# Kernel inputs kept in one mapping on the shared object, and the ordering wait on the expert accumulator in the mixture-of-experts loop

A Trainium2 kernel in raw Bass, reviewed for correctness before it was run.

## The reference

~~~python
import numpy as np
import jax
import jax.numpy as jnp
def _softmax(x, axis=-1):
    return jax.nn.softmax(x, axis=axis)
def _gelu(x):
    return jax.nn.gelu(x, approximate=True)
def _silu(x):
    return jax.nn.silu(x)
def _sigmoid(x):
    return jax.nn.sigmoid(x)
def _layernorm(x, axis=-1, eps=1e-05):
    m = jnp.mean(x, axis=axis, keepdims=True)
    v = jnp.var(x, axis=axis, keepdims=True)
    return (x - m) / jnp.sqrt(v + eps)
def _scatter_add(tgt, idx, src, axis=0):
    return tgt.at[idx].add(src)
def _segment_sum(src, seg, n):
    return jax.ops.segment_sum(src, seg, n)
kernel_name = 'mk_macaron_d2_jaxref_r8_4e11c7'
def setup_inputs(seed: int=0):
    np.random.seed(seed)
    _w = jnp.asarray
    def _L0_attn_setup():
        import jax, jax.numpy as jnp
        import numpy as np
        HIDDEN = 512
        N_HEADS = 32
        N_KV = 8
        HEAD_DIM = HIDDEN // N_HEADS
        Q_PER_KV = N_HEADS // N_KV
        SEQ = 256
        ROPE_BASE = 1000000.0
        POS_SCALE = 1.0
        SM_SCALE = 1.0 / HEAD_DIM
        BLOCK = 64
        LOCAL_BLOCKS = 16
        VERT_STRIDE = 8
        def _blocksparse_mask(seq_len):
            nb = seq_len // BLOCK
            qb = np.arange(nb)[:, None]
            kb = np.arange(nb)[None, :]
            bmask = (kb <= qb) & ((qb - kb < LOCAL_BLOCKS) | ((kb + 1) % VERT_STRIDE == 0))
            emask = np.kron(bmask, np.ones((BLOCK, BLOCK), dtype=bool))
            i = np.arange(seq_len)
            emask &= i[:, None] >= i[None, :]
            return jnp.asarray(emask)
        def _rope(x, cos, sin):
            x1, x2 = jnp.split(x, 2, axis=-1)
            rot = jnp.concatenate([-x2, x1], axis=-1)
            return x * cos[None, :, None, :] + rot * sin[None, :, None, :]
        key = jax.random.key(seed)
        k1, k2, k3, k4, k5 = jax.random.split(key, 5)
        qkv_out = (N_HEADS + 2 * N_KV) * HEAD_DIM
        return {'hidden_states': jax.random.normal(k1, (1, SEQ, HIDDEN), dtype=jnp.float32), 'w_qkv': jax.random.normal(k2, (qkv_out, HIDDEN), dtype=jnp.float32) * 0.02, 'b_qkv': jnp.zeros((qkv_out,), dtype=jnp.float32), 'w_dense': jax.random.normal(k3, (HIDDEN, HIDDEN), dtype=jnp.float32) * 0.02, 'b_dense': jnp.zeros((HIDDEN,), dtype=jnp.float32)}
    _L0_attn_in = _L0_attn_setup()
    def _L0_ffn_setup():
        import jax, jax.numpy as jnp
        import numpy as np
        H = 512
        I = 256
        E = 16
        TOPK = 4
        SI = 256
        key = jax.random.key(seed)
        ks = jax.random.split(key, 9)
        s = 0.02
        return {'hidden_states': jax.random.normal(ks[0], (2, 256, H), dtype=jnp.float32), 'gate_w': jax.random.normal(ks[1], (E, H), dtype=jnp.float32) * s, 'bias': jnp.zeros((E,), dtype=jnp.float32), 'Wg': jax.random.normal(ks[2], (E, I, H), dtype=jnp.float32) * s, 'Wu': jax.random.normal(ks[3], (E, I, H), dtype=jnp.float32) * s, 'Wd': jax.random.normal(ks[4], (E, H, I), dtype=jnp.float32) * s, 'Sg': jax.random.normal(ks[5], (SI, H), dtype=jnp.float32) * s, 'Su': jax.random.normal(ks[6], (SI, H), dtype=jnp.float32) * s, 'Sd': jax.random.normal(ks[7], (H, SI), dtype=jnp.float32) * s}
    _L0_ffn_in = _L0_ffn_setup()
    def _L1_attn_setup():
        import jax, jax.numpy as jnp
        import numpy as np
        H = 512
        D = H // 4
        key = jax.random.key(seed)
        k1, k2, k3, k4, k5 = jax.random.split(key, 5)
        x = jax.random.normal(k1, (4, 512, H), dtype=jnp.float32)
        s_in = 1.0 / np.sqrt(H)
        Wqkv = jax.random.normal(k2, (H, 3 * D), dtype=jnp.float32) * s_in
        bqkv = jax.random.normal(k3, (3 * D,), dtype=jnp.float32) * 0.01
        Wo = jax.random.normal(k4, (D, H), dtype=jnp.float32) * (1.0 / np.sqrt(D))
        bo = jax.random.normal(k5, (H,), dtype=jnp.float32) * 0.01
        return {'x': x, 'Wqkv': Wqkv, 'bqkv': bqkv, 'Wo': Wo, 'bo': bo}
    _L1_attn_in = _L1_attn_setup()
    def _L1_ffn_setup():
        import jax, jax.numpy as jnp
        import numpy as np
        B, L, H, Dh, M = (4, 256, 16, 32, 128)
        D = H * Dh
        key = jax.random.key(seed)
        kx, ku, kd, kp = jax.random.split(key, 4)
        x = jax.random.normal(kx, (B, L, D), dtype=jnp.float32)
        up = jax.random.normal(ku, (H, Dh, M), dtype=jnp.float32)
        down = jax.random.normal(kd, (H, M, Dh), dtype=jnp.float32)
        perm = jax.random.permutation(kp, D)
        return {'x': x, 'up': up, 'down': down, 'perm': perm}
    _L1_ffn_in = _L1_ffn_setup()
    _d = {'L0_attn_hidden_states': _L0_attn_in['hidden_states'], 'L0_attn_w_qkv': _L0_attn_in['w_qkv'], 'L0_attn_b_qkv': _L0_attn_in['b_qkv'], 'L0_attn_w_dense': _L0_attn_in['w_dense'], 'L0_attn_b_dense': _L0_attn_in['b_dense'], 'L0_ffn_gate_w': _L0_ffn_in['gate_w'], 'L0_ffn_bias': _L0_ffn_in['bias'], 'L0_ffn_Wg': _L0_ffn_in['Wg'], 'L0_ffn_Wu': _L0_ffn_in['Wu'], 'L0_ffn_Wd': _L0_ffn_in['Wd'], 'L0_ffn_Sg': _L0_ffn_in['Sg'], 'L0_ffn_Su': _L0_ffn_in['Su'], 'L0_ffn_Sd': _L0_ffn_in['Sd'], 'L1_attn_Wqkv': _L1_attn_in['Wqkv'], 'L1_attn_bqkv': _L1_attn_in['bqkv'], 'L1_attn_Wo': _L1_attn_in['Wo'], 'L1_attn_bo': _L1_attn_in['bo'], 'L1_ffn_up': _L1_ffn_in['up'], 'L1_ffn_down': _L1_ffn_in['down'], 'L1_ffn_perm': _L1_ffn_in['perm']}
    _x0 = _d['L0_attn_hidden_states']
    _d['L0_attn_hidden_states'] = jax.random.normal(jax.random.fold_in(jax.random.key(seed), 1), (1, 1024, 512), dtype=_x0.dtype)
    del _x0
    return _d
def reference(L0_attn_hidden_states, L0_attn_w_qkv, L0_attn_b_qkv, L0_attn_w_dense, L0_attn_b_dense, L0_ffn_gate_w, L0_ffn_bias, L0_ffn_Wg, L0_ffn_Wu, L0_ffn_Wd, L0_ffn_Sg, L0_ffn_Su, L0_ffn_Sd, L1_attn_Wqkv, L1_attn_bqkv, L1_attn_Wo, L1_attn_bo, L1_ffn_up, L1_ffn_down, L1_ffn_perm):
    def _L0_attn_ref(hidden_states, w_qkv, b_qkv, w_dense, b_dense):
        import jax, jax.numpy as jnp
        import numpy as np
        HIDDEN = 512
        N_HEADS = 32
        N_KV = 8
        HEAD_DIM = HIDDEN // N_HEADS
        Q_PER_KV = N_HEADS // N_KV
        SEQ = 256
        ROPE_BASE = 1000000.0
        POS_SCALE = 1.0
        SM_SCALE = 1.0 / HEAD_DIM
        BLOCK = 64
        LOCAL_BLOCKS = 16
        VERT_STRIDE = 8
        def _blocksparse_mask(seq_len):
            nb = seq_len // BLOCK
            qb = np.arange(nb)[:, None]
            kb = np.arange(nb)[None, :]
            bmask = (kb <= qb) & ((qb - kb < LOCAL_BLOCKS) | ((kb + 1) % VERT_STRIDE == 0))
            emask = np.kron(bmask, np.ones((BLOCK, BLOCK), dtype=bool))
            i = np.arange(seq_len)
            emask &= i[:, None] >= i[None, :]
            return jnp.asarray(emask)
        def _rope(x, cos, sin):
            x1, x2 = jnp.split(x, 2, axis=-1)
            rot = jnp.concatenate([-x2, x1], axis=-1)
            return x * cos[None, :, None, :] + rot * sin[None, :, None, :]
        B, S, _ = hidden_states.shape
        qkv = jnp.einsum('bsh,oh->bso', hidden_states, w_qkv) + b_qkv
        qkv = qkv.reshape(B, S, N_KV, Q_PER_KV + 2, HEAD_DIM)
        q = qkv[:, :, :, :Q_PER_KV].reshape(B, S, N_HEADS, HEAD_DIM)
        k = qkv[:, :, :, Q_PER_KV]
        v = qkv[:, :, :, Q_PER_KV + 1]
        inv_freq = 1.0 / ROPE_BASE ** (jnp.arange(0, HEAD_DIM, 2, dtype=jnp.float32) / HEAD_DIM)
        t = jnp.arange(S, dtype=jnp.float32) * POS_SCALE
        freqs = jnp.outer(t, inv_freq)
        emb = jnp.concatenate([freqs, freqs], axis=-1)
        cos, sin = (jnp.cos(emb), jnp.sin(emb))
        q = _rope(q, cos, sin)
        k = _rope(k, cos, sin)
        k = jnp.repeat(k, Q_PER_KV, axis=2)
        v = jnp.repeat(v, Q_PER_KV, axis=2)
        mask = _blocksparse_mask(S)
        scores = jnp.einsum('bqhd,bkhd->bhqk', q, k) * SM_SCALE
        scores = jnp.where(mask[None, None], scores, jnp.finfo(scores.dtype).min)
        probs = jax.nn.softmax(scores, axis=-1)
        ctx = jnp.einsum('bhqk,bkhd->bqhd', probs, v).reshape(B, S, HIDDEN)
        out = jnp.einsum('bsh,oh->bso', ctx, w_dense) + b_dense
        return out
    def _L0_ffn_ref(hidden_states, gate_w, bias, Wg, Wu, Wd, Sg, Su, Sd):
        import jax, jax.numpy as jnp
        import numpy as np
        H = 512
        I = 256
        E = 16
        TOPK = 4
        SI = 256
        orig_shape = hidden_states.shape
        x = hidden_states.reshape(-1, orig_shape[-1])
        scores = jax.nn.sigmoid(x @ gate_w.T) + bias
        topk_w, topk_idx = jax.lax.top_k(scores, TOPK)
        topk_w = topk_w / (jnp.sum(topk_w, axis=-1, keepdims=True) + 1e-20)
        cw = jnp.sum(jax.nn.one_hot(topk_idx, E, dtype=x.dtype) * topk_w[..., None], axis=1)
        g = jnp.einsum('th,eih->eti', x, Wg)
        u = jnp.einsum('th,eih->eti', x, Wu)
        z = jax.nn.silu(g) * u
        zw = z * cw.T[:, :, None]
        out = jnp.einsum('eti,ehi->th', zw, Wd)
        out = out + jax.nn.silu(x @ Sg.T) * (x @ Su.T) @ Sd.T
        return out.reshape(orig_shape)
    def _L1_attn_ref(x, Wqkv, bqkv, Wo, bo):
        import jax, jax.numpy as jnp
        import numpy as np
        H = 512
        D = H // 4
        B, S, C = x.shape
        d = C // 4
        qkv = jnp.einsum('bsc,cf->bsf', x, Wqkv) + bqkv
        qkv = qkv.reshape(B, S, 3, d)
        q, k, v = (qkv[:, :, 0], qkv[:, :, 1], qkv[:, :, 2])
        scale = 1.0 / jnp.sqrt(jnp.float32(d)).astype(x.dtype)
        attn = jnp.einsum('bqd,bkd->bqk', q, k) * scale
        attn = jax.nn.softmax(attn, axis=-1)
        out = jnp.einsum('bqk,bkd->bqd', attn, v)
        return jnp.einsum('bqd,dc->bqc', out, Wo) + bo
    def _L1_ffn_ref(x, up, down, perm):
        import jax, jax.numpy as jnp
        import numpy as np
        B, L, H, Dh, M = (4, 256, 16, 32, 128)
        D = H * Dh
        b, l, Dm = x.shape
        h, d = (up.shape[0], up.shape[1])
        unperm = jnp.argsort(perm)
        t = x.reshape(b * l, Dm)
        t = t[:, perm]
        t = t.reshape(b * l, h, d)
        t = jnp.einsum('bhd,hdm->bhm', t, up)
        t = jax.nn.gelu(t, approximate=False)
        t = jnp.einsum('bhm,hmd->bhd', t, down)
        t = t.reshape(b * l, h * d)
        t = t[:, unperm]
        out = t.reshape(b, l, Dm)
        return out
    x = L0_attn_hidden_states
    x = x + 0.5 * _L0_ffn_ref(_layernorm(x, axis=-1), L0_ffn_gate_w, L0_ffn_bias, L0_ffn_Wg, L0_ffn_Wu, L0_ffn_Wd, L0_ffn_Sg, L0_ffn_Su, L0_ffn_Sd)
    x = x + _L0_attn_ref(_layernorm(x, axis=-1), L0_attn_w_qkv, L0_attn_b_qkv, L0_attn_w_dense, L0_attn_b_dense)
    x = x + 0.5 * _L0_ffn_ref(_layernorm(x, axis=-1), L0_ffn_gate_w, L0_ffn_bias, L0_ffn_Wg, L0_ffn_Wu, L0_ffn_Wd, L0_ffn_Sg, L0_ffn_Su, L0_ffn_Sd)
    x = x + 0.5 * _L1_ffn_ref(_layernorm(x, axis=-1), L1_ffn_up, L1_ffn_down, L1_ffn_perm)
    x = x + _L1_attn_ref(_layernorm(x, axis=-1), L1_attn_Wqkv, L1_attn_bqkv, L1_attn_Wo, L1_attn_bo)
    x = x + 0.5 * _L1_ffn_ref(_layernorm(x, axis=-1), L1_ffn_up, L1_ffn_down, L1_ffn_perm)
    return x
_drawn_inputs = setup_inputs
def setup_inputs(seed=0):
    import zlib
    import numpy as np
    out = dict(_drawn_inputs(seed))
    spreads = {'L0_attn_b_qkv': (0.0, 0.1), 'L0_attn_b_dense': (0.0, 0.1), 'L0_ffn_bias': (0.0, 0.616)}
    factors = {'L0_attn_w_qkv': 3.731,
     'L0_ffn_gate_w': 5.002,
     'L0_ffn_Wg': 3.767,
     'L0_ffn_Wu': 3.732,
     'L0_ffn_Wd': 3.71,
     'L1_attn_bqkv': 64.0,
     'L1_attn_bo': 64.0}
    for name, (base, spread) in spreads.items():
        noise = np.random.default_rng([zlib.crc32(name.encode()), seed]).standard_normal(out[name].shape)
        drawn = base * np.exp(spread * noise) if base else spread * noise
        out[name] = jnp.asarray(drawn.astype(out[name].dtype))
    for name, factor in factors.items():
        out[name] = (out[name] * factor).astype(out[name].dtype)
    return out
~~~

## The kernel before

This version passed the check below.

Parts that the change does not touch are left out, as marked.

~~~python
from contextlib import ExitStack
import concourse.bass as bass
from concourse import mybir
ALU = mybir.AluOpType
ACT = mybir.ActivationFunctionType
AX = mybir.AxisListType
F32 = mybir.dt.float32
F32R = mybir.dt.float32r
BF16 = mybir.dt.bfloat16
I32 = mybir.dt.int32
P = 128
S = 1024
H = 512
T = S // P
KT = H // P
CH = 512
NCH = S // CH
EPS = 1e-5
E = 16
TOPK = 4
NE = E + 1
FI = 256
IT = FI // P
GU_COLS = KT * 2 * FI
W_COLS = GU_COLS + IT * H
class Shared:
    def semaphore(self, name):
        self.taken.append(self.nc.alloc_semaphore(name=name))
        return self.taken[-1]
    def release(self):
# ... lines 31 to 35 left out
        for s in self.taken:
            self.nc.release_semaphore(s)
# ... lines 38 to 90 left out
def moe_layer(m, name):
    nc = m.nc
    with ExitStack() as ctx:
        def sb(what, shape, dt=F32):
            return ctx.enter_context(nc.sbuf_tensor(f"{name}_{what}", shape, dt))
        def pb(what, shape, dt=F32):
            return ctx.enter_context(nc.psum_tensor(f"{name}_{what}", shape, dt))
        def sem(what):
            return m.semaphore(f"{name}_{what}")
# ... lines 100 to 106 left out
        gate_bias = sb("gate_bias", [E, 1])
        tie = sb("tie", [P, E * E])
        score_t = sb("score_t", [E, S])
        score_tb = sb("score_tb", [E, S])
# ... lines 111 to 126 left out
        nm = NormSems(sem)
        gate_in, gate_w = sem("gate_in"), sem("gate_w")
        raw_in = [sem(f"raw_in{s}") for s in range(2)]
        w_hi_done, w_ready = sem("w_hi_done"), sem("w_ready")
        logits_done, sig_done, score_b, score_turned, score_done = (
            sem("logits_done"), sem("sig_done"), sem("score_b"), sem("score_turned"), sem("score_done"))
        compared, tied, route, init_done = sem("compared"), sem("tied"), sem("route"), sem("init_done")
        gu_done, silu_done, z_done = sem("gu_done"), sem("silu_done"), sem("z_done")
        zt_done, zt_hi_done, zt_lo_done = sem("zt_done"), sem("zt_hi_done"), sem("zt_lo_done")
        y_done, acc_done, x_done = sem("y_done"), sem("acc_done"), sem("x_done")
        def gu_w(w, k):
            return w[:, k * 2 * FI:(k + 1) * 2 * FI]
        def down_w(w, i):
            return w[:, GU_COLS + i * H:GU_COLS + (i + 1) * H]
        block = ctx.enter_context(nc.Block())
        @block.sync
        def _(sp):
            sp.dma_start(gate_raw[:, :, :], m.gate_w).then_inc(gate_in, 16)
            sp.dma_start(gate_bias[:, :], m.gate_bias).then_inc(gate_in, 16)
            sp.dma_start(tie[:, :], m.tie).then_inc(gate_in, 16)
            def load(slot, e):
                sp.dma_start(raw[slot][:, 0:GU_COLS], m.w_gu[e]).then_inc(raw_in[slot], 16)
                sp.dma_start(raw[slot][:, GU_COLS:W_COLS], m.w_down[e]).then_inc(raw_in[slot], 16)
            load(0, 0)
            with sp.Fori(0, E // 2) as i:
                sp.wait_ge(w_ready, i * 2 + 1)
                load(1, i * 2 + 1)
                load(0, i * 2 + 2)
        @block.gpsimd
        def _(pool):
            def split(slot, uses, e):
                pool.wait_ge(raw_in[slot], uses * 32 + 32)
                nc.gpsimd.tensor_tensor(w_hi[slot][:, :], raw[slot][:, :], m.zero[:, 0:1].broadcast_to([P, W_COLS]),
                                        ALU.add).then_inc(w_hi_done, 1)
                pool.wait_ge(w_hi_done, e + 1)
                nc.gpsimd.tensor_tensor(w_lo[slot][:, :], raw[slot][:, :], w_hi[slot][:, :].bitcast(F32),
                                        ALU.subtract).then_inc(w_ready, 1)
            rstd_gpsimd(m, pool, nm)
            split(0, 0, 0)
            pool.wait_ge(gate_in, 48)
            nc.gpsimd.tensor_copy(gate_hi[:, :, :], gate_raw[:, :, :]).then_inc(gate_w, 1)
            pool.wait_ge(gate_w, 1)
            nc.gpsimd.tensor_tensor(gate_lo[:, :, :], gate_raw[:, :, :], gate_hi[:, :, :].bitcast(F32),
                                    ALU.subtract).then_inc(gate_w, 1)
            pool.wait_ge(sig_done, NCH)
            nc.gpsimd.tensor_scalar(score_tb[:, :], score_t[:, :], gate_bias[:, 0:1], None, ALU.add).then_inc(score_b, 1)
            first = tie[:, :].rearrange("p (a b) -> p a b", a=E).unsqueeze(1).broadcast_to([P, T, E, E])
            pool.wait_ge(compared, 2)
            nc.gpsimd.tensor_tensor(equal[:, :, :, :], equal[:, :, :, :], first, ALU.mult).then_inc(tied, 1)
# ... lines 176 to 183 left out
        def _(pe):
            def turn_z(b, s):
# ... lines 186 to 188 left out
                last.then_inc(zt_done, 1)
            def gate_up(s, slot, t):
                product(nc, gu[s][:, :], [(m.xt_hi[:, k, t * P:(t + 1) * P], m.xt_lo[:, k, t * P:(t + 1) * P],
                                           gu_w(w_hi[slot], k), gu_w(w_lo[slot], k)) for k in range(KT)]).then_inc(gu_done, 1)
            def down(b, s, slot):
                pe.wait_ge(zt_lo_done, b + 1)
                last = product(nc, y[s][:, :], [(zt_hi[s][:, j * P:(j + 1) * P], zt_lo[s][:, j * P:(j + 1) * P],
# ... lines 196 to 199 left out
            pe.wait_ge(nm.xt_lo, T)
            pe.wait_ge(gate_w, 2)
            for c in range(NCH):
                cols = slice(c * CH, (c + 1) * CH)
# ... lines 204 to 206 left out
            for t in range(T):
# ... lines 208 to 216 left out
                if t >= 1:
                    if t >= 3:
                        pe.wait_ge(acc_done, t - 2)
                    down(t - 1, (t - 1) % 2, 0)
            with pe.Fori(0, E // 2) as i:
                for half in range(2):
                    slot = 1 - half
                    pe.wait_ge(w_ready, i * 2 + half + 2)
                    for t in range(T):
                        b = i * (2 * T) + ((1 + half) * T + t)
                        turn_z(b - 1, (t - 1) % 2)
                        gate_up(t % 2, slot, t)
                        pe.wait_ge(acc_done, b - 2)
                        down(b - 1, (t - 1) % 2, slot if t else 1 - slot)
            b = NE * T
            turn_z(b - 1, (b - 1) % 2)
            pe.wait_ge(acc_done, b - 2)
            down(b - 1, (b - 1) % 2, 0)
        @block.scalar
# ... lines 236 to 270 left out
        def _(dve):
# ... lines 272 to 278 left out
            def add(b, s, t, weight):
                dve.wait_ge(y_done, b + 1)
                nc.vector.scalar_tensor_tensor(out=acc[:, t, :], in0=y[s][:, :], scalar=weight, in1=acc[:, t, :],
                                               op0=ALU.mult, op1=ALU.add).then_inc(acc_done, 1)
            nc.vector.memset(acc[:, :, :], 0.0).then_inc(init_done, 1)
            nc.vector.memset(cw[:, :, 0:1], 1.0).then_inc(init_done, 1)
            normalise_vector(m, dve, nm, lambda t: lo_tile(m, dve, nm, turn[t % 2], t))
            dve.wait_ge(init_done, 2)
            for t in range(T):
# ... lines 288 to 292 left out
                if t == 4:
                    dve.wait_ge(score_done, 1)
                    mine = score[:, :, :].unsqueeze(3).broadcast_to([P, T, E, E])
                    other = score[:, :, :].unsqueeze(2).broadcast_to([P, T, E, E])
                    nc.vector.tensor_tensor(beats[:, :, :, :], other, mine, ALU.is_gt).then_inc(compared, 1)
                    nc.vector.tensor_tensor(equal[:, :, :, :], other, mine, ALU.is_equal).then_inc(compared, 1)
                if t == 7:
# ... lines 300 to 310 left out
                    dve.wait_ge(route, 5)
                    nc.vector.tensor_tensor(cw[:, :, 1:NE], chosen[:, :, :],
                                            inv_total[:, :].unsqueeze(2).broadcast_to([P, T, E]), ALU.mult).then_inc(route, 1)
            dve.wait_ge(route, 6)
            with dve.Fori(0, E // 2) as i:
                for half in range(2):
                    for t in range(T):
                        b = i * (2 * T) + ((1 + half) * T + t)
                        zt_lo_of(b - 1, (t - 1) % 2)
                        z_of(b, t % 2)
                        before = (t - 1) % T
                        e = i * 2 + (half if t == 0 else half + 1)
                        dve.wait_ge(acc_done, b - T)
                        add(b - 1, (t - 1) % 2, before, cw[:, before, bass.ds(e, 1)])
            b = NE * T
            zt_lo_of(b - 1, (b - 1) % 2)
            dve.wait_ge(acc_done, b - T + 1)
            add(b - 1, (b - 1) % 2, T - 1, cw[:, T - 1, E:NE])
            for t in range(T):
                dve.wait_ge(acc_done, b - T + t + 1)
                nc.vector.scalar_tensor_tensor(out=m.x[:, t, :], in0=acc[:, t, :], scalar=0.5, in1=m.x[:, t, :],
                                               op0=ALU.mult, op1=ALU.add).then_inc(x_done, 1)
def butterfly_layer(m, name):
    nc = m.nc
    HEADS, DH, M = 16, 32, 128
    QH = P // DH
    TC = CH // P
    with ExitStack() as ctx:
        def sb(what, shape, dt=F32):
            return ctx.enter_context(nc.sbuf_tensor(f"{name}_{what}", shape, dt))
        def pb(what, shape, dt=F32):
            return ctx.enter_context(nc.psum_tensor(f"{name}_{what}", shape, dt))
        def sem(what):
            return m.semaphore(f"{name}_{what}")
        perm_row_i = sb("perm_row_i", [P, H], I32)
        perm_row = sb("perm_row", [P, H])
        perm_col_i = sb("perm_col_i", [P, KT], I32)
        perm_col = sb("perm_col", [P, KT])
        index_row = sb("index_row", [P, H])
        index_col = sb("index_col", [P, KT])
        gather = sb("gather", [P, KT, H], F32R)
        spread = sb("spread", [P, KT, H], F32R)
        up = sb("up", [P, KT, M])
        down = sb("down", [P, HEADS, DH])
        t_in = sb("t_in", [P, KT, S])
        hid = [sb(f"hid{s}", [P, QH, CH]) for s in range(2)]
# ... lines 357 to 360 left out
        dn = [pb(f"dn{s}", [P, CH]) for s in range(2)]
        nm = NormSems(sem)
        perm_in, w_in, perm_f, maps = sem("perm_in"), sem("w_in"), sem("perm_f"), sem("maps")
        io_done, io_read = sem("io_done"), sem("io_read")
        up_done, gelu_done, dn_done, d_hi_done, d_lo_done = (
            sem("up_done"), sem("gelu_done"), sem("dn_done"), sem("d_hi_done"), sem("d_lo_done"))
        UNITS = NCH * KT
        def around(u):
            return KT + u - 1 if 1 <= u <= 2 * KT else None
        block = ctx.enter_context(nc.Block())
        @block.sync
        def _(sp):
            sp.dma_start(perm_row_i[:, :], m.perm.rearrange("(a h) -> a h", a=1).broadcast_to([P, H])).then_inc(perm_in, 16)
            sp.dma_start(perm_col_i[:, :], m.perm_col).then_inc(perm_in, 16)
            sp.dma_start(index_row[:, :], m.index_row.rearrange("(a h) -> a h", a=1).broadcast_to([P, H])).then_inc(perm_in, 16)
            sp.dma_start(index_col[:, :], m.index_col).then_inc(perm_in, 16)
            sp.dma_start(up[:, :, :], m.up).then_inc(w_in, 16)
            sp.dma_start(down[:, :, :], m.down).then_inc(w_in, 16)
        @block.gpsimd
        def _(pool):
            rstd_gpsimd(m, pool, nm)
        @block.tensor
        def _(pe):
            def columns(n):
                c, j = divmod(n, KT)
                if n >= 2:
                    pe.wait_ge(io_read, n - 1)
                for k in range(KT):
                    for half in (m.xt_hi, m.xt_lo):
                        last = nc.tensor.matmul(io[n % 2][:, :], gather[:, k, j * P:(j + 1) * P],
# ... lines 391 to 405 left out
            pe.wait_ge(maps, 2)
            pe.wait_ge(w_in, 32)
            for n in range(KT):
                columns(n)
# ... lines 410 to 451 left out
        def _(dve):
            def read(n):
# ... lines 454 to 457 left out
                else:
                    t = n - UNITS
                    nc.vector.scalar_tensor_tensor(out=m.x[:, t, :], in0=io[n % 2][:, :], scalar=0.5, in1=m.x[:, t, :],
                                                   op0=ALU.mult, op1=ALU.add).then_inc(io_read, 1)
            dve.wait_ge(perm_in, 64)
            nc.vector.tensor_copy(perm_row[:, :], perm_row_i[:, :]).then_inc(perm_f, 1)
            nc.vector.tensor_copy(perm_col[:, :], perm_col_i[:, :]).then_inc(perm_f, 1)
            dve.wait_ge(perm_f, 2)
            for k in range(KT):
# ... lines 467 to 484 left out
def full_attention_layer(m, name):
    nc = m.nc
    D = H // 4
    SCALE = float(D) ** -0.5
    with ExitStack() as ctx:
        def sb(what, shape, dt=F32):
            return ctx.enter_context(nc.sbuf_tensor(f"{name}_{what}", shape, dt))
        def pb(what, shape, dt=F32):
            return ctx.enter_context(nc.psum_tensor(f"{name}_{what}", shape, dt))
        def sem(what):
            return m.semaphore(f"{name}_{what}")
        w_raw = sb("w_raw", [P, KT, 3 * D])
        w_hi = sb("w_hi", [P, KT, 3 * D], F32R)
        w_lo = sb("w_lo", [P, KT, 3 * D], F32R)
        wo_raw = sb("wo_raw", [P, H])
        wo_hi = sb("wo_hi", [P, H], F32R)
        wo_lo = sb("wo_lo", [P, H], F32R)
        b_qkv = sb("b_qkv", [P, 3])
        b_out = sb("b_out", [P, H])
        qk_hi = [sb(f"{a}_hi", [P, S], F32R) for a in "qk"]
        qk_lo = [sb(f"{a}_lo", [P, S], F32R) for a in "qk"]
# ... lines 506 to 520 left out
        nm = NormSems(sem)
        w_in, b_in, w_half, w_ready, x_biased = sem("w_in"), sem("b_in"), sem("w_half"), sem("w_ready"), sem("x_biased")
        pj_done, qk_hi_done, qk_read, vt_read = sem("pj_done"), sem("qk_hi_done"), sem("qk_read"), sem("vt_read")
        o_hi_done, o_read, x_done = sem("o_hi_done"), sem("o_read"), sem("x_done")
        vt_done, v_hi_done, v_lo_done = sem("vt_done"), sem("v_hi_done"), sem("v_lo_done")
        sc_done, top_done, bias_done, prob_done = sem("sc_done"), sem("top_done"), sem("bias_done"), sem("prob_done")
        pt_done, pt_hi_done, pt_lo_done = sem("pt_done"), sem("pt_hi_done"), sem("pt_lo_done")
        inv_done = sem("inv_done")
        PROJ = 3 * NCH
        block = ctx.enter_context(nc.Block())
        @block.sync
        def _(sp):
            sp.dma_start(w_raw[:, :, :], m.w1_qkv).then_inc(w_in, 16)
            sp.dma_start(wo_raw[:, :], m.w1_out).then_inc(w_in, 16)
            sp.dma_start(b_qkv[:, :], m.b1_qkv).then_inc(b_in, 16)
            sp.dma_start(b_out[:, :], m.b1_out.rearrange("(a h) -> a h", a=1).broadcast_to([P, H])).then_inc(b_in, 16)
        @block.gpsimd
        def _(pool):
            pool.wait_ge(w_in, 32)
            nc.gpsimd.tensor_copy(w_hi[:, :, :], w_raw[:, :, :]).then_inc(w_half, 1)
            nc.gpsimd.tensor_copy(wo_hi[:, :], wo_raw[:, :]).then_inc(w_half, 1)
            rstd_gpsimd(m, pool, nm)
            pool.wait_ge(w_half, 2)
            nc.gpsimd.tensor_tensor(w_lo[:, :, :], w_raw[:, :, :], w_hi[:, :, :].bitcast(F32), ALU.subtract).then_inc(w_ready, 1)
            nc.gpsimd.tensor_tensor(wo_lo[:, :], wo_raw[:, :], wo_hi[:, :].bitcast(F32), ALU.subtract).then_inc(w_ready, 1)
            pool.wait_ge(b_in, 32)
            pool.wait_ge(nm.xn, T)
            nc.gpsimd.tensor_tensor(m.x[:, :, :], m.x[:, :, :], b_out[:, :].unsqueeze(1).broadcast_to([P, T, H]),
                                    ALU.add).then_inc(x_biased, 1)
        @block.tensor
# ... lines 551 to 603 left out
        def _(act):
            for t in range(T):
                hi_tile(m, act, nm, sc[t % 2][:, 0:CH], t)
            act.wait_ge(b_in, 32)
            for u in range(PROJ):
                a, c = divmod(u, NCH)
                act.wait_ge(pj_done, u + 1)
                cols = slice(c * CH, (c + 1) * CH)
                if a < 2:
                    nc.scalar.activation(qk_hi[a][:, cols], pj[u % 2][:, :], ACT.Identity, bias=b_qkv[:, a:a + 1]).then_inc(qk_hi_done, 1)
                else:
                    nc.scalar.activation(vt[:, cols], pj[u % 2][:, :], ACT.Identity, bias=b_qkv[:, a:a + 1]).then_inc(vt_read, 1)
            def probabilities(t):
                act.wait_ge(bias_done, t + 1)
# ... lines 618 to 672 left out
def causal_attention_layer(m, name):
    nc = m.nc
    HD, KV, QPK = 16, 8, 4
    HEADS = KV * QPK
    SCALE = 1.0 / HD
    QK_ROWS = (KV + HEADS) * HD
    Q_PART = (0, 0, 1, 0, 1, 2)
    K_PART = (0, 1, 0, 2, 1, 0)
    STACK = len(Q_PART) * HD
    MROWS = 3
    with ExitStack() as outer:
        def sem(what):
            return m.semaphore(f"{name}_{what}")
        parts_dram = nc.dram_tensor(f"{name}_parts", [3, QK_ROWS, S], BF16, kind="Internal").ap()
        v_all = outer.enter_context(nc.sbuf_tensor(f"{name}_v_all", [P, T, KV, 2 * HD], F32))
        ks = outer.enter_context(nc.sbuf_tensor(f"{name}_ks", [P, KV * S], BF16))
        with ExitStack() as ctx:
            def sb(what, shape, dt=F32):
                return ctx.enter_context(nc.sbuf_tensor(f"{name}_{what}", shape, dt))
            def pb(what, shape, dt=F32):
                return ctx.enter_context(nc.psum_tensor(f"{name}_{what}", shape, dt))
            WQ = (HEADS + 2 * KV) * HD
            w_raw = sb("w_raw", [P, KT, WQ])
            w_hi = sb("w_hi", [P, KT, WQ], F32R)
            w_lo = sb("w_lo", [P, KT, WQ], F32R)
            b_qkv = sb("b_qkv", [P, WQ // P])
            cos = sb("cos", [P, S])
            sin = sb("sin", [P, S])
            swap_raw = sb("swap_raw", [P, P])
            swap = sb("swap", [P, P], F32R)
            q_hi = [sb(f"q_hi{s}", [P, CH], F32R) for s in range(2)]
            q_lo = [sb(f"q_lo{s}", [P, CH], F32R) for s in range(2)]
# ... lines 705 to 708 left out
            NPB = 4
# ... lines 710 to 714 left out
            nm = NormSems(sem)
            w_in, c_in, w_half, w_ready, v_init = sem("w_in"), sem("c_in"), sem("w_half"), sem("w_ready"), sem("v_init")
            pj_done, hi_done, lo_done, cos_done, rot_done, sin_done = (
                sem("pj_done"), sem("hi_done"), sem("lo_done"), sem("cos_done"), sem("rot_done"), sem("sin_done"))
            turned_done, p1_done, rest_done, p2_done, p3_done = (
                sem("turned_done"), sem("p1_done"), sem("rest_done"), sem("p2_done"), sem("p3_done"))
            v_read, vt_done, v_done = sem("v_read"), sem("vt_done"), sem("v_done")
            part_out = [sem(f"part_out{s}") for s in range(NPB)]
            UNITS = WQ // P * NCH
            V_UNITS = (NCH, 2 * NCH)
            TURN = [n for n in range(UNITS) if not V_UNITS[0] <= n < V_UNITS[1]]
            number = {n: r for r, n in enumerate(TURN)}
            with nc.Block() as block:
                @block.sync
                def _(sp):
                    sp.dma_start(w_raw[:, :, :], m.w_qkv).then_inc(w_in, 16)
                    sp.dma_start(swap_raw[:, :], m.swap).then_inc(w_in, 16)
                    sp.dma_start(b_qkv[:, :], m.b_qkv).then_inc(c_in, 16)
                    sp.dma_start(cos[:, :], m.cos).then_inc(c_in, 16)
                    sp.dma_start(sin[:, :], m.sin).then_inc(c_in, 16)
                    for n in TURN:
                        j, c = divmod(n, NCH)
                        r = number[n]
                        row = (j if j == 0 else j - 1) * P
                        sp.wait_ge(p3_done, r + 1)
                        sp.dma_start(parts_dram[:, row:row + P, c * CH:(c + 1) * CH].rearrange("a p s -> p a s"),
                                     part[r % NPB][:, :, :]).then_inc(part_out[r % NPB], 16)
                    for s in range(NPB):
                        sp.wait_ge(part_out[s], 16 * len(range(s, len(TURN), NPB)))
                @block.gpsimd
                def _(pool):
                    nc.gpsimd.memset(v_all[:, :, :, :], 0.0).then_inc(v_init, 1)
                    pool.wait_ge(w_in, 32)
                    nc.gpsimd.tensor_copy(w_hi[:, :, :], w_raw[:, :, :]).then_inc(w_half, 1)
                    nc.gpsimd.tensor_copy(swap[:, :], swap_raw[:, :]).then_inc(w_half, 1)
                    rstd_gpsimd(m, pool, nm)
                    pool.wait_ge(w_half, 2)
                    nc.gpsimd.tensor_tensor(w_lo[:, :, :], w_raw[:, :, :], w_hi[:, :, :].bitcast(F32),
                                            ALU.subtract).then_inc(w_ready, 1)
                    pool.wait_ge(v_init, 1)
# ... lines 755 to 810 left out
                def _(act):
                    for t in range(T):
                        hi_tile(m, act, nm, xp[t % 2], t)
                    act.wait_ge(c_in, 48)
                    for n in range(UNITS + 4):
                        if n < UNITS:
                            j, c = divmod(n, NCH)
                            act.wait_ge(pj_done, n + 1)
                            if n in number:
# ... lines 820 to 822 left out
                                nc.scalar.activation(q_hi[r % 2][:, :], pj[n % 2][:, :], ACT.Identity,
                                                     bias=b_qkv[:, j:j + 1]).then_inc(hi_done, 1)
                            else:
                                nc.scalar.activation(vt[:, c * CH:(c + 1) * CH], pj[n % 2][:, :], ACT.Identity,
                                                     bias=b_qkv[:, j:j + 1]).then_inc(v_read, 1)
                        if n - 2 in number:
                            r = number[n - 2]
# ... lines 830 to 838 left out
                def _(dve):
                    normalise_vector(m, dve, nm, lambda t: lo_tile(m, dve, nm, xp[t % 2], t))
                    dve.wait_ge(c_in, 48)
                    for n in range(UNITS + 1):
                        j, c = divmod(n, NCH)
# ... lines 844 to 867 left out
        with ExitStack() as ctx:
            def sb(what, shape, dt=F32):
                return ctx.enter_context(nc.sbuf_tensor(f"{name}_{what}", shape, dt))
            def pb(what, shape, dt=F32):
                return ctx.enter_context(nc.psum_tensor(f"{name}_{what}", shape, dt))
            QG = QPK * S
            TC = CH // P
            qs = sb("qs", [P, HEADS * S], BF16)
            v_now = sb("v_now", [P, T, 2 * HD])
            masks = sb("masks", [P, 2, P])
            mask_qk = sb("mask_qk", [P, P], BF16)
            mask_kq = sb("mask_kq", [P, P], BF16)
            ident = sb("ident", [P, P], BF16)
            warm = sb("warm", [1, 1])
            top = sb("top", [P, NCH, T, QPK])
# ... lines 883 to 894 left out
            small_f = small[:, :].bitcast(F32)
            c_in2, consts, stack_in = sem("c_in2"), sem("consts"), sem("stack_in")
            mx_done, mx_read, neg_chain, neg_done, neg_turn, neg_read = (
                sem("mx_done"), sem("mx_read"), sem("neg_chain"), sem("neg_done"), sem("neg_turn"), sem("neg_read"))
            neg_in = [sem(f"neg_in{h}") for h in range(NCH)]
            sc_done, exp_done, v_ready, pv_done = sem("sc_done"), sem("exp_done"), sem("v_ready"), sem("pv_done")
            po_read, out_turn, inv_done, ctx_done = sem("po_read"), sem("out_turn"), sem("inv_done"), sem("ctx_done")
            MAX_UNITS = [(t, kc, a) for t in range(T) for kc in range(t * P // CH + 1) for a in range(QPK // 2)]
            NMU = len(MAX_UNITS)
            HALF0 = sum(t < TC for t, _, _ in MAX_UNITS)
            STEPS = [(c, kb) for c in range(NCH) for kb in range((c + 1) * TC)]
            NS = len(STEPS)
            C0 = TC
            NEG_OPS = (4, 5)
            LOADS = 2 * len(Q_PART)
            with nc.Block() as block:
                @block.sync
                def _(sp):
                    sp.dma_start(masks[:, :, :], m.masks).then_inc(c_in2, 16)
                    def load(g):
                        for a in range(len(Q_PART)):
                            rows = slice(a * HD, (a + 1) * HD)
                            sp.dma_start(ks[rows, bass.ds(g * S, S)],
                                         parts_dram[K_PART[a], bass.ds(g * HD, HD), :]).then_inc(stack_in, 16)
                            sp.dma_start(qs[rows, bass.ds(g * QG, QG)].rearrange("d (h s) -> d h s", h=QPK),
                                         parts_dram[Q_PART[a], bass.ds(g * (QPK * HD) + KV * HD, QPK * HD), :].rearrange(
                                             "(h d) s -> d h s", h=QPK)).then_inc(stack_in, 16)
                    load(0)
                    with sp.Fori(1, KV) as g:
                        sp.wait_ge(stack_in, g * (16 * LOADS))
                        load(g)
# ... lines 926 to 1038 left out
                def _(act):
# ... lines 1040 to 1044 left out
                    def group(g, more):
# ... lines 1046 to 1055 left out
                        if more:
                            read_maxima(g + 1, 1)
                    nc.scalar.activation(warm[:, :], m.ident[0:1, 0:1], ACT.Exp).then_inc(exp_done, 2)
                    for h in range(NCH):
                        read_maxima(0, h)
# ... lines 1061 to 1064 left out
                def _(dve):
# ... lines 1066 to 1101 left out
                    def normalise(g, c):
# ... lines 1103 to 1106 left out
                        nc.vector.tensor_tensor(m.xn[:, c * TC:(c + 1) * TC, bass.ds(g * (QPK * HD), QPK * HD)].rearrange(
                            "p t (h d) -> p t h d", h=QPK), o[:, :, :, 0:HD],
                            inv[:, :, :].unsqueeze(3).broadcast_to([P, TC, QPK, HD]), ALU.mult).then_inc(ctx_done, 1)
                    def group(g, more):
                        for u in range(NS):
# ... lines 1112 to 1126 left out
                    dve.sem_inc(ctx_done, 1)
                    dve.wait_ge(c_in2, 16)
                    nc.vector.tensor_copy(mask_qk[:, :], masks[:, 0, :]).then_inc(consts, 1)
                    nc.vector.tensor_copy(mask_kq[:, :], masks[:, 1, :]).then_inc(consts, 1)
                    nc.vector.tensor_copy(ident[:, :], m.ident[:, :]).then_inc(consts, 1)
                    for i in range(NMU):
                        maximum(0, i)
# ... lines 1134 to 1139 left out
        with ExitStack() as ctx:
            def sb(what, shape, dt=F32):
                return ctx.enter_context(nc.sbuf_tensor(f"{name}_{what}", shape, dt))
            def pb(what, shape, dt=F32):
                return ctx.enter_context(nc.psum_tensor(f"{name}_{what}", shape, dt))
            wd_raw = sb("wd_raw", [P, KT, H])
            wd_hi = sb("wd_hi", [P, KT, H], F32R)
            wd_lo = sb("wd_lo", [P, KT, H], F32R)
            b_out = sb("b_out", [P, H])
            xp = [pb(f"xpd{s}", [P, CH]) for s in range(2)]
            yp = [pb(f"yp{s}", [P, CH]) for s in range(2)]
            cm = NormSems(sem, "ctx")
            wd_in, wd_half, wd_ready, x_biased, y_done, x_done = (
                sem("wd_in"), sem("wd_half"), sem("wd_ready"), sem("x_biased"), sem("y_done"), sem("x_done"))
            with nc.Block() as block:
                @block.sync
                def _(sp):
                    sp.dma_start(wd_raw[:, :, :], m.w_dense).then_inc(wd_in, 16)
                    sp.dma_start(b_out[:, :], m.b_dense.rearrange("(a h) -> a h", a=1).broadcast_to([P, H])).then_inc(wd_in, 16)
                @block.gpsimd
                def _(pool):
                    pool.wait_ge(wd_in, 32)
                    nc.gpsimd.tensor_copy(wd_hi[:, :, :], wd_raw[:, :, :]).then_inc(wd_half, 1)
                    pool.wait_ge(wd_half, 1)
                    nc.gpsimd.tensor_tensor(wd_lo[:, :, :], wd_raw[:, :, :], wd_hi[:, :, :].bitcast(F32),
                                            ALU.subtract).then_inc(wd_ready, 1)
                    nc.gpsimd.tensor_tensor(m.x[:, :, :], m.x[:, :, :], b_out[:, :].unsqueeze(1).broadcast_to([P, T, H]),
                                            ALU.add).then_inc(x_biased, 1)
                @block.tensor
                def _(pe):
                    for t in range(T):
# ... lines 1171 to 1183 left out
                @block.vector
                def _(dve):
                    for t in range(T):
                        lo_tile(m, dve, cm, xp[t % 2], t)
                    dve.wait_ge(x_biased, 1)
                    for t in range(T):
                        dve.wait_ge(y_done, t + 1)
                        nc.vector.tensor_tensor(m.x[:, t, :], yp[t % 2][:, :], m.x[:, t, :], ALU.add).then_inc(x_done, 1)
def program(nc, m_in, out, stages):
    m = Shared()
    m.nc = nc
    m.taken = []
    for what, ap in m_in.items():
        m.__dict__[what] = ap
    layers = {"moe": moe_layer, "causal": causal_attention_layer, "butter": butterfly_layer, "full": full_attention_layer}
    with ExitStack() as ctx:
        def sb(what, shape, dt=F32):
            return ctx.enter_context(nc.sbuf_tensor(what, shape, dt))
        m.x = sb("x", [P, T, H])
        m.xn = sb("xn", [P, T, H])
        m.xt_hi = sb("xt_hi", [P, KT, S], F32R)
        m.xt_lo = sb("xt_lo", [P, KT, S], F32R)
        m.ident = sb("ident", [P, P])
        m.stats = sb("stats", [P, T, 6])
        m.mean_var = sb("mean_var", [P, T, 2])
        m.var_eps = sb("var_eps", [P, T])
        m.minus_half = sb("minus_half", [P, T])
        m.zero = sb("zero", [P, 1])
        m.rstd = sb("rstd", [P, T])
        x_in = ctx.enter_context(nc.semaphore("x_in"))
        x_out = ctx.enter_context(nc.semaphore("x_out"))
        with nc.Block() as block:
            @block.gpsimd
            def _(pool):
                nc.gpsimd.memset(m.minus_half[:, :], -0.5)
                nc.gpsimd.memset(m.zero[:, :], 0.0)
            @block.sync
            def _(sp):
                sp.dma_start(m.x[:, :, :], m.hidden.rearrange("(t p) h -> p t h", p=P)).then_inc(x_in, 16)
                sp.dma_start(m.ident[:, :], m.identity).then_inc(x_in, 16)
                sp.wait_ge(x_in, 32)
        for n, stage in enumerate(stages):
            layers[stage](m, f"{stage}{n}")
            m.release()
        with nc.Block() as block:
            @block.sync
            def _(sp):
                sp.dma_start(out.rearrange("(t p) h -> p t h", p=P), m.x[:, :, :]).then_inc(x_out, 16)
                sp.wait_ge(x_out, 16)
STAGES = ("moe", "causal", "moe", "butter", "full", "butter")
def layout(inputs):
    import numpy as np
    f = np.ascontiguousarray
    i = {k: np.asarray(v) for k, v in inputs.items()}
    d = {}
    def by_partition(w):
        return f(w.reshape(w.shape[0] // P, P, w.shape[1]).transpose(1, 0, 2))
    d["hidden"] = f(i["L0_attn_hidden_states"].reshape(S, H))
    gate = np.concatenate([i["L0_ffn_Sg"][None], i["L0_ffn_Wg"]])
    up = np.concatenate([i["L0_ffn_Su"][None], i["L0_ffn_Wu"]])
    down = np.concatenate([i["L0_ffn_Sd"][None], i["L0_ffn_Wd"]])
    gu = np.concatenate([gate, up], axis=1).transpose(0, 2, 1)
    d["w_gu"] = f(gu.reshape(NE, KT, P, 2 * FI).transpose(0, 2, 1, 3).reshape(NE, P, GU_COLS))
    d["w_down"] = f(down.transpose(0, 2, 1).reshape(NE, IT, P, H).transpose(0, 2, 1, 3).reshape(NE, P, IT * H))
    router = np.zeros((H, P), np.float32)
    router[:, :E] = i["L0_ffn_gate_w"].T
    d["gate_w"] = by_partition(router)
    d["gate_bias"] = f(i["L0_ffn_bias"].reshape(E, 1))
    kv, hd, qpk = 8, 16, 4
    w = i["L0_attn_w_qkv"].reshape(kv, qpk + 2, hd, H)
    b = i["L0_attn_b_qkv"].reshape(kv, qpk + 2, hd)
    w = np.concatenate([w[:, qpk].reshape(-1, H), w[:, qpk + 1].reshape(-1, H), w[:, :qpk].reshape(-1, H)])
    b = np.concatenate([b[:, qpk].reshape(-1), b[:, qpk + 1].reshape(-1), b[:, :qpk].reshape(-1)])
    d["w_qkv"] = by_partition(w.T)
    d["b_qkv"] = f(b.reshape(-1, P).T)
    d["w_dense"] = by_partition(i["L0_attn_w_dense"].T)
    d["b_dense"] = f(i["L0_attn_b_dense"])
    d["perm"] = f(i["L1_ffn_perm"])
# ... lines 1262 to 1275 left out
    d["cos"] = f(np.tile(np.cos(angle), (2 * P // hd, 1)).astype(np.float32))
    d["sin"] = f(np.tile(np.sin(angle), (2 * P // hd, 1)).astype(np.float32))
# ... lines 1278 to 1287 left out
def kernel(**inputs):
# ... lines 1289 to 1294 left out
    for name, a in layout(inputs).items():
        arrays[f"in_{name}"] = a
        aps[name] = nc.dram_tensor(f"in_{name}", a.shape, _mybir.dt.from_np(a.dtype), kind="ExternalInput").ap()
    out = nc.dram_tensor("out", (S, H), _mybir.dt.from_np(_np.dtype("float32")), kind="ExternalOutput").ap()
# ... lines 1299 to 1302 left out
~~~

## The change

The DRAM inputs are no longer copied one by one into the attributes of the shared object. They stay in the mapping that `program` receives and are looked up by name, so that DRAM inputs and SBUF tensors no longer share a namespace. In the expert loop the Vector engine's wait before each accumulation into `acc` is brought to the same form as the wait in the epilogue, `b - T + 1`.

~~~diff
--- before.py
+++ after.py
@@ -140,14 +140,14 @@
             return w[:, GU_COLS + i * H:GU_COLS + (i + 1) * H]
         block = ctx.enter_context(nc.Block())
         @block.sync
         def _(sp):
-            sp.dma_start(gate_raw[:, :, :], m.gate_w).then_inc(gate_in, 16)
-            sp.dma_start(gate_bias[:, :], m.gate_bias).then_inc(gate_in, 16)
-            sp.dma_start(tie[:, :], m.tie).then_inc(gate_in, 16)
+            sp.dma_start(gate_raw[:, :, :], m.dram["gate_w"]).then_inc(gate_in, 16)
+            sp.dma_start(gate_bias[:, :], m.dram["gate_bias"]).then_inc(gate_in, 16)
+            sp.dma_start(tie[:, :], m.dram["tie"]).then_inc(gate_in, 16)
             def load(slot, e):
-                sp.dma_start(raw[slot][:, 0:GU_COLS], m.w_gu[e]).then_inc(raw_in[slot], 16)
-                sp.dma_start(raw[slot][:, GU_COLS:W_COLS], m.w_down[e]).then_inc(raw_in[slot], 16)
+                sp.dma_start(raw[slot][:, 0:GU_COLS], m.dram["w_gu"][e]).then_inc(raw_in[slot], 16)
+                sp.dma_start(raw[slot][:, GU_COLS:W_COLS], m.dram["w_down"][e]).then_inc(raw_in[slot], 16)
             load(0, 0)
             with sp.Fori(0, E // 2) as i:
                 sp.wait_ge(w_ready, i * 2 + 1)
                 load(1, i * 2 + 1)
@@ -319,9 +319,9 @@
                         zt_lo_of(b - 1, (t - 1) % 2)
                         z_of(b, t % 2)
                         before = (t - 1) % T
                         e = i * 2 + (half if t == 0 else half + 1)
-                        dve.wait_ge(acc_done, b - T)
+                        dve.wait_ge(acc_done, b - T + 1)
                         add(b - 1, (t - 1) % 2, before, cw[:, before, bass.ds(e, 1)])
             b = NE * T
             zt_lo_of(b - 1, (b - 1) % 2)
             dve.wait_ge(acc_done, b - T + 1)
@@ -369,14 +369,14 @@
             return KT + u - 1 if 1 <= u <= 2 * KT else None
         block = ctx.enter_context(nc.Block())
         @block.sync
         def _(sp):
-            sp.dma_start(perm_row_i[:, :], m.perm.rearrange("(a h) -> a h", a=1).broadcast_to([P, H])).then_inc(perm_in, 16)
-            sp.dma_start(perm_col_i[:, :], m.perm_col).then_inc(perm_in, 16)
-            sp.dma_start(index_row[:, :], m.index_row.rearrange("(a h) -> a h", a=1).broadcast_to([P, H])).then_inc(perm_in, 16)
-            sp.dma_start(index_col[:, :], m.index_col).then_inc(perm_in, 16)
-            sp.dma_start(up[:, :, :], m.up).then_inc(w_in, 16)
-            sp.dma_start(down[:, :, :], m.down).then_inc(w_in, 16)
+            sp.dma_start(perm_row_i[:, :], m.dram["perm"].rearrange("(a h) -> a h", a=1).broadcast_to([P, H])).then_inc(perm_in, 16)
+            sp.dma_start(perm_col_i[:, :], m.dram["perm_col"]).then_inc(perm_in, 16)
+            sp.dma_start(index_row[:, :], m.dram["index_row"].rearrange("(a h) -> a h", a=1).broadcast_to([P, H])).then_inc(perm_in, 16)
+            sp.dma_start(index_col[:, :], m.dram["index_col"]).then_inc(perm_in, 16)
+            sp.dma_start(up[:, :, :], m.dram["up"]).then_inc(w_in, 16)
+            sp.dma_start(down[:, :, :], m.dram["down"]).then_inc(w_in, 16)
         @block.gpsimd
         def _(pool):
             rstd_gpsimd(m, pool, nm)
         @block.tensor
@@ -529,12 +529,12 @@
         PROJ = 3 * NCH
         block = ctx.enter_context(nc.Block())
         @block.sync
         def _(sp):
-            sp.dma_start(w_raw[:, :, :], m.w1_qkv).then_inc(w_in, 16)
-            sp.dma_start(wo_raw[:, :], m.w1_out).then_inc(w_in, 16)
-            sp.dma_start(b_qkv[:, :], m.b1_qkv).then_inc(b_in, 16)
-            sp.dma_start(b_out[:, :], m.b1_out.rearrange("(a h) -> a h", a=1).broadcast_to([P, H])).then_inc(b_in, 16)
+            sp.dma_start(w_raw[:, :, :], m.dram["w1_qkv"]).then_inc(w_in, 16)
+            sp.dma_start(wo_raw[:, :], m.dram["w1_out"]).then_inc(w_in, 16)
+            sp.dma_start(b_qkv[:, :], m.dram["b1_qkv"]).then_inc(b_in, 16)
+            sp.dma_start(b_out[:, :], m.dram["b1_out"].rearrange("(a h) -> a h", a=1).broadcast_to([P, H])).then_inc(b_in, 16)
         @block.gpsimd
         def _(pool):
             pool.wait_ge(w_in, 32)
             nc.gpsimd.tensor_copy(w_hi[:, :, :], w_raw[:, :, :]).then_inc(w_half, 1)
@@ -726,13 +726,13 @@
             number = {n: r for r, n in enumerate(TURN)}
             with nc.Block() as block:
                 @block.sync
                 def _(sp):
-                    sp.dma_start(w_raw[:, :, :], m.w_qkv).then_inc(w_in, 16)
-                    sp.dma_start(swap_raw[:, :], m.swap).then_inc(w_in, 16)
-                    sp.dma_start(b_qkv[:, :], m.b_qkv).then_inc(c_in, 16)
-                    sp.dma_start(cos[:, :], m.cos).then_inc(c_in, 16)
-                    sp.dma_start(sin[:, :], m.sin).then_inc(c_in, 16)
+                    sp.dma_start(w_raw[:, :, :], m.dram["w_qkv"]).then_inc(w_in, 16)
+                    sp.dma_start(swap_raw[:, :], m.dram["swap"]).then_inc(w_in, 16)
+                    sp.dma_start(b_qkv[:, :], m.dram["b_qkv"]).then_inc(c_in, 16)
+                    sp.dma_start(cos[:, :], m.dram["cos"]).then_inc(c_in, 16)
+                    sp.dma_start(sin[:, :], m.dram["sin"]).then_inc(c_in, 16)
                     for n in TURN:
                         j, c = divmod(n, NCH)
                         r = number[n]
                         row = (j if j == 0 else j - 1) * P
@@ -909,9 +909,9 @@
             LOADS = 2 * len(Q_PART)
             with nc.Block() as block:
                 @block.sync
                 def _(sp):
-                    sp.dma_start(masks[:, :, :], m.masks).then_inc(c_in2, 16)
+                    sp.dma_start(masks[:, :, :], m.dram["masks"]).then_inc(c_in2, 16)
                     def load(g):
                         for a in range(len(Q_PART)):
                             rows = slice(a * HD, (a + 1) * HD)
                             sp.dma_start(ks[rows, bass.ds(g * S, S)],
@@ -1153,10 +1153,10 @@
                 sem("wd_in"), sem("wd_half"), sem("wd_ready"), sem("x_biased"), sem("y_done"), sem("x_done"))
             with nc.Block() as block:
                 @block.sync
                 def _(sp):
-                    sp.dma_start(wd_raw[:, :, :], m.w_dense).then_inc(wd_in, 16)
-                    sp.dma_start(b_out[:, :], m.b_dense.rearrange("(a h) -> a h", a=1).broadcast_to([P, H])).then_inc(wd_in, 16)
+                    sp.dma_start(wd_raw[:, :, :], m.dram["w_dense"]).then_inc(wd_in, 16)
+                    sp.dma_start(b_out[:, :], m.dram["b_dense"].rearrange("(a h) -> a h", a=1).broadcast_to([P, H])).then_inc(wd_in, 16)
                 @block.gpsimd
                 def _(pool):
                     pool.wait_ge(wd_in, 32)
                     nc.gpsimd.tensor_copy(wd_hi[:, :, :], wd_raw[:, :, :]).then_inc(wd_half, 1)
@@ -1192,10 +1192,9 @@
 def program(nc, m_in, out, stages):
     m = Shared()
     m.nc = nc
     m.taken = []
-    for what, ap in m_in.items():
-        m.__dict__[what] = ap
+    m.dram = m_in
     layers = {"moe": moe_layer, "causal": causal_attention_layer, "butter": butterfly_layer, "full": full_attention_layer}
     with ExitStack() as ctx:
         def sb(what, shape, dt=F32):
             return ctx.enter_context(nc.sbuf_tensor(what, shape, dt))
@@ -1218,10 +1217,10 @@
                 nc.gpsimd.memset(m.minus_half[:, :], -0.5)
                 nc.gpsimd.memset(m.zero[:, :], 0.0)
             @block.sync
             def _(sp):
-                sp.dma_start(m.x[:, :, :], m.hidden.rearrange("(t p) h -> p t h", p=P)).then_inc(x_in, 16)
-                sp.dma_start(m.ident[:, :], m.identity).then_inc(x_in, 16)
+                sp.dma_start(m.x[:, :, :], m.dram["hidden"].rearrange("(t p) h -> p t h", p=P)).then_inc(x_in, 16)
+                sp.dma_start(m.ident[:, :], m.dram["identity"]).then_inc(x_in, 16)
                 sp.wait_ge(x_in, 32)
         for n, stage in enumerate(stages):
             layers[stage](m, f"{stage}{n}")
             m.release()
~~~

## The check

The check is the build for the chip, then a run in the instruction-level simulator with its race detector on. The run must end, and the outputs must be finite and agree with the reference within bounds. The ways it can end:

A. it passes
B. a data race: two accesses to the same memory (SBUF, PSUM or DRAM) that nothing orders, a PSUM bank conflict among them
C. a semaphore race: a wait that different increments can meet, or an increment or clear that is not ordered with a wait and can change what the wait sees
D. deadlock or hang: instructions wait on each other for ever, whether the build finds the cycle, the simulator stops, or the run times out
E. NaN or inf turns up in an output or on the way
F. wrong values: finite, but they differ from the reference by more than the check allows
G. a read of memory that was never written or still holds another tile's data, or an access out of bounds
H. the build refuses the kernel: no space, an operand or instruction that the hardware rules do not allow, or a check of the builder such as low-precision accumulation
I. the chip stops the program with an error

## The review, before the run

The change has two parts: a renaming of every DRAM input access, and one semaphore threshold in `moe_layer`. The threshold deserves the least trust, so it comes first.

**`acc_done` on the Vector engine.** Only `add` increments this semaphore, once per call, through `.then_inc(acc_done, 1)`. `add(n)` therefore brings it to n + 1. The preamble must issue `add(0)` to `add(6)`, the loop issues `add(b - 1)` for b = 8..135, and the epilogue issues `add(135)`. That is 7 + 128 + 1 = 136 increments. The last closing wait, `b - T + t + 1` with b = 136 and t = 7, is also 136.

**What the wait has to cover.** In trip b, `add(b - 1)` reads and writes `acc[:, before, :]`. The previous writer of that slice is `add(b - 1 - T)`, whose increment makes the count b - T. The old threshold was exact. The new one, `b - T + 1`, also waits for `add(b - T)`, which works on the next slice. It is stricter, so it removes no ordering on `acc`.

**Can the stricter wait hang?** When the engine reaches it in trip b, it has already issued `add(0)` to `add(b - 2)`, which is b - 1 increments. The wait needs b - 7.
- First trip, b = 8: needs 1, with 7 issued.
- Second half, t = 0, b = 16: needs 9, with 15 issued.
- Last trip, b = 135: needs 128, with 134 issued.

The wait never depends on its own `add` or on a later one.

**Cycle through TensorE.** `down(b - 1)` follows `pe.wait_ge(acc_done, b - 2)`, which frees the `y` buffer read by `add(b - 3)`. The adds that the new Vector wait names, up to `add(b - T)` = `add(b - 8)`, are older than that. Their `y_done` counts were already waited for inside those same calls. No new cross-engine edge closes a cycle.

**Semaphore race.** `acc_done` has a single incrementing engine with in-order adds, so each threshold has one meaning. The initial `acc` memset stays ordered by `dve.wait_ge(init_done, 2)`. Release between layers is untouched.

**Loop expression.** `b - T + 1` is affine in `i`: 16·i + 8·half + t + 1. The surrounding waits already use that form (`b + 1`, `b - 2`). The weight index `e` and the choice of `before` are unchanged. At t = 0, `before` is 7 and e is 2i + half, the previous expert.

**Renamed inputs.** `program` now sets `m.dram = m_in`. The old code called `m_in.items()`, so it is a mapping, and `kernel` fills `aps[name]` from the keys of `layout`. Every visible use has moved, and each key equals the old attribute name:
- mixture of experts: `gate_w`, `gate_bias`, `tie`, `w_gu`, `w_down`;
- butterfly: `perm`, `perm_col`, `index_row`, `index_col`, `up`, `down`;
- full attention: `w1_qkv`, `w1_out`, `b1_qkv`, `b1_out`;
- causal attention: `w_qkv`, `swap`, `b_qkv`, `cos`, `sin`, `masks`, `w_dense`, `b_dense`;
- program: `hidden`, `identity`.

Uses such as `m.ident`, `m.zero`, `m.x`, `m.xn`, `m.xt_hi` and `m.rstd` name SBUF tensors assigned separately in `program`. They never came from the mapping. The assignment of `m.dram` precedes the first layer call.

A leftover `m.<input>` in an unshown part would raise an attribute error at build. The visible sync blocks already load every input that the layers consume, so this is unlikely.

**DMA shapes and dynamic indices.** `m.dram["w_gu"][e]` is the same access pattern as before. The largest prefetch is e = 16 with `NE` = 17, so it is in bounds. All `rearrange` and `broadcast_to` calls and all increments of 16 are unchanged.

**Buffers and numerics.** No tile, PSUM bank, dtype or arithmetic operation changes, so space, rounding and initialisation stay as in the version that passed. The cost is at most a slightly later start of an add.

Chances: A 96%, B 0.6%, C 0.6%, D 0.8%, E 0.1%, F 0.4%, G 0.2%, H 1.2%, I 0.1%.

Forecast: A.

## The result

The version passed the check.

## Why

The change has two parts: one semaphore threshold in `moe_layer`, and the way the DRAM inputs are reached. The version before passed the same check, so only these two could have broken it.

**The threshold still covers the accumulator slice.** `add` is the only incrementer of `acc_done` among the lines shown: `op0=ALU.mult, op1=ALU.add).then_inc(acc_done, 1)`. After `add(n)` the count is n + 1.

In trip b the loop calls `add(b - 1, (t - 1) % 2, before, ...)`. From b = 9 on, the previous add on that slice is `add(b - 1 - T)`, which takes the count to b - T; for b = 8 the previous writer is the memset, ordered by `dve.wait_ge(init_done, 2)`. The old wait asked for exactly that, and the new `dve.wait_ge(acc_done, b - T + 1)` asks for one add more. Asking for more drops no ordering. The passing version before shows that the smaller number also served.

**The threshold can always be met.** The matching `down(t - 1, (t - 1) % 2, 0)` in the TensorE preamble runs for t = 1 to 7. That points to `add(0)` to `add(6)` before the Vector loop, in Vector lines that are left out.

| trip b | adds already issued | new wait |
|---|---|---|
| 8 | 7 | 1 |
| 16 | 15 | 9 |
| 135 | 134 | 128 |

In general b - 1 adds are issued and b - 7 are needed. The total is 7 + 128 + 1 = 136, which is also the last closing wait, `b - T + t + 1` with b = 136 and t = 7.

A threshold of b in this place would have made the engine wait for its own next `add`, a hang (not run).

**A second chain gives the same order.** `add(b - 1)` also waits for `y_done` to reach b. TensorE issues `down(b - 1)` only after `pe.wait_ge(acc_done, b - 2)`. If each `down` raises `y_done` once, a satisfied `y_done` wait already implies b - 2 finished adds, more than b - 7.

The increment of `y_done` is among the lines left out. Whether the race detector would accept that chain alone was not run.

**The inputs keep their names.** `m.dram = m_in` is set before any layer is called. Each lookup uses the old attribute name as its key, and the slices, `rearrange` and `broadcast_to` calls after it are unchanged. `load(0, i * 2 + 2)` still reaches expert 16 of `NE` = 17.

One remaining `m.w_down` or `m.masks` would have stopped the build with an attribute error (not run). The pass shows that no such use remains on a path that the build executes.

**What is not settled.** Both thresholds passed, so the runs do not show that the extra add in the wait was needed. By the counts it was not. Nothing shown measures whether the later start costs time.

## On a chip

No run on a chip is shown. The Trainium skill's page "VectorE: DVE Perf Modes" warns that the drain between Vector instructions does not make a same-engine read-after-write safe without a semaphore. The code keeps such a wait in front of each add in the loop, but timing on silicon and the cost of the stricter threshold remain open.

## The review in hindsight

The forecast was right. The deciding step was to find the previous writer of the slice, "`add(b - 1 - T)`, whose increment makes the count b - T", and then to set the new threshold against the adds already issued: 7 against 1 in the first trip, 134 against 128 in the last. The first count answers the race and the second rules out that the engine waits for its own later add; the paragraph on TensorE answers the cycle between engines.

The check of the renamed inputs was also sound. It matched keys to old attributes layer by layer, and separated the SBUF tensors such as `m.ident` from the inputs.

One thing was left unused. The review followed `pe.wait_ge(acc_done, b - 2)` only to rule out a cycle. The same line, together with the `y_done` wait inside `add`, suggests that the b - 7 adds are finished before the accumulation starts. That would have shown that the changed wait probably decides very little in either direction. It does not alter the conclusion.

## What to carry to other kernels

When a semaphore threshold moves, count two things in the first and last trip: the increment of the last instruction that touched the same bytes, and the increments already issued when the waiter gets there. With increments of 1, a threshold below the first count no longer gives that order by itself, and where the waiting engine makes all the increments, one above the second hangs. For a threshold between the two, still check the trips in the middle, that the threshold has one meaning, as it has where all increments come from one engine in order, and that the producers of the increments it counts do not depend on anything the waiter issues after the wait. When names move to another container, list every use by layer and keep apart those names that were assigned elsewhere.
